# A change to a kernel

A Trainium2 kernel in raw Bass. Each change is traced through the code before it is run; then its result is given, and at the end why.

## The inputs

From the reference program:

~~~python
kernel_name = 'mk_adaln_d1_jaxref_r4_969ac7'
_drawn_inputs = setup_inputs
def setup_inputs(seed: int=0):
    np.random.seed(seed)
    _w = jnp.asarray
    def _L0_attn_setup():
        import jax, jax.numpy as jnp
        import numpy as np
        HIDDEN = 512
        NUM_HEADS = 16
        HEAD_DIM = HIDDEN // NUM_HEADS
        RANK = 64
        BATCH = 1
        SEQ = 512
        key = jax.random.key(seed)
        k1, k2, k3, k4, k5 = jax.random.split(key, 5)
        s_in = 0.02
        return {'hidden_states': jax.random.normal(k1, (BATCH, SEQ, HIDDEN), jnp.float32), 'Wq': jax.random.normal(k2, (RANK, HIDDEN), jnp.float32) * s_in, 'Wk': jax.random.normal(k3, (RANK, HIDDEN), jnp.float32) * s_in, 'Wv': jax.random.normal(k4, (HIDDEN, HIDDEN), jnp.float32) * s_in, 'Wo': jax.random.normal(k5, (HIDDEN, HIDDEN), jnp.float32) * s_in}
    _L0_attn_in = _L0_attn_setup()
    def _L0_ffn_setup():
        import math
        import jax, jax.numpy as jnp
        import numpy as np
        DIM = 512
        RANK = 8
        B, T = (4, 1024)
        def _orthogonal(key, n):
            a = jax.random.normal(key, (n, n), dtype=jnp.float32)
            q, r = jnp.linalg.qr(a)
            q = q * jnp.sign(jnp.diagonal(r))[None, :]
            return q
        key = jax.random.key(seed)
        kx, kf = jax.random.split(key)
        x = jax.random.normal(kx, (B, T, DIM), dtype=jnp.float32)
        fkeys = jax.random.split(kf, RANK)
        factors = jnp.stack([_orthogonal(fkeys[r], DIM) * (r + 1) ** (-0.5) for r in range(RANK)])
        bias = jnp.zeros((DIM,), dtype=jnp.float32)
        return {'x': x, 'factors': factors, 'bias': bias}
    _L0_ffn_in = _L0_ffn_setup()
    _L0_c = _w((lambda *s: np.random.randn(*s).astype(np.float32) * 0.05)(4, 512))
    _L0_wmod = _w((lambda *s: np.random.randn(*s).astype(np.float32) * 0.05)(512, 6 * 512) * 512 ** (-0.5))
    _d = {'L0_attn_hidden_states': _L0_attn_in['hidden_states'], 'L0_attn_Wq': _L0_attn_in['Wq'], 'L0_attn_Wk': _L0_attn_in['Wk'], 'L0_attn_Wv': _L0_attn_in['Wv'], 'L0_attn_Wo': _L0_attn_in['Wo'], 'L0_ffn_factors': _L0_ffn_in['factors'], 'L0_ffn_bias': _L0_ffn_in['bias'], 'L0_c': _L0_c, 'L0_wmod': _L0_wmod}
    _x0 = _d['L0_attn_hidden_states']
    _d['L0_attn_hidden_states'] = jax.random.normal(jax.random.fold_in(jax.random.key(seed), 1), (4, 1024, 512), dtype=_x0.dtype)
    del _x0
    return _d
def setup_inputs(seed=0):
    import zlib
    import numpy as np
    out = dict(_drawn_inputs(seed))
    spreads = {'L0_ffn_bias': (0.0, 0.877)}
    factors = {'L0_attn_Wq': 7.96, 'L0_attn_Wk': 7.449, 'L0_attn_Wv': 7.243, 'L0_attn_Wo': 7.234}
    for name, (base, spread) in spreads.items():
        noise = np.random.default_rng([zlib.crc32(name.encode()), seed]).standard_normal(out[name].shape)
        drawn = base * np.exp(spread * noise) if base else spread * noise
        out[name] = jnp.asarray(drawn.astype(out[name].dtype))
    for name, factor in factors.items():
        out[name] = (out[name] * factor).astype(out[name].dtype)
    return out
~~~

## The kernel

This version passes the check below. Parts that the changes do not touch are left out, as marked.

~~~python
from contextlib import ExitStack
import concourse.bass as bass
from concourse import mybir
F32 = mybir.dt.float32
F32R = mybir.dt.float32r
ACT = mybir.ActivationFunctionType
ALU = mybir.AluOpType
AX_X = mybir.AxisListType.X
P = 128
EPS = 1e-5
GATE_STEPS = 4
GATE_FLOOR = 0.25
SA, CA, GA, SB, CB, GB = range(6)
def adaln_block(nc, x, wqk_t, wv, wo_t, factors, bias, c_t, wmod, out):
    tokens, D = x.shape
    B = c_t.shape[1] // (D // P)
    C = D // P
    TB = tokens // B // P
    T = tokens // P
    PAIRS, PB = T // 2, TB // 2
    KEYS = TB * P
    R = wqk_t.shape[1] // 2
    NF = factors.shape[0]
    HALF = TB // 2
    NS = 3
# ... lines 26 to 29 left out
    gate_rows = nc.dram_tensor("gate_rows", [2, B, D], F32, kind="Internal").ap()
    with ExitStack() as ctx:
        def sb(name, shape, dt=F32, stack=ctx):
            return stack.enter_context(nc.sbuf_tensor(name, shape, dt))
        def bank(name, columns=D):
            return ctx.enter_context(nc.psum_tensor(name, [P, columns], F32))
        def sem(name):
            return ctx.enter_context(nc.semaphore(name))
# ... lines 38 to 56 left out
        bias_bc = sb("bias_bc", [P, D])
        wvo_hi = sb("wvo_hi", [P, C, D], F32R)
        wvo_lo = sb("wvo_lo", [P, C, D], F32R)
        wqk_hi = sb("wqk_hi", [P, C, 2 * R], F32R)
        wqk_lo = sb("wqk_lo", [P, C, 2 * R], F32R)
        xn = sb("xn", [P, D])
# ... lines 63 to 65 left out
        qk_hi = sb("qk_hi", [P, PB, 2 * P], F32R)
        qk_lo = sb("qk_lo", [P, PB, 2 * P], F32R)
        k_both = sb("k_both", [P, 2 * PB, 2 * P], F32R)
# ... lines 69 to 76 stand in the diff
            wmod_1 = sb("wmod_1", [P, C, 2 * D], F32, setup)
            wmod_2 = sb("wmod_2", [P, C, 2 * D], F32, setup)
# ... lines 79 to 84 stand in the diff
        v_hi = sb("v_hi", [P, 2 * TB, D], F32R)
        v_lo = sb("v_lo", [P, 2 * TB, D], F32R)
        pt_hi = sb("pt_hi", [P, TB, P], F32R)
        pt_lo = sb("pt_lo", [P, TB, P], F32R)
        probs = sb("probs", [P, KEYS])
        qs_hi = sb("qs_hi", [P, 2 * P], F32R)
        qs_lo = sb("qs_lo", [P, 2 * P], F32R)
        h2_hi = sb("h2_hi", [P, C, P], F32R)
        h2_lo = sb("h2_lo", [P, C, P], F32R)
        f_hi = sb("f_hi", [P, C, D], F32R)
        f_lo = sb("f_lo", [P, C, D], F32R)
        x2n = sb("x2n", [P, D])
        attn = sb("attn", [P, D])
        ffn = sb("ffn", [P, D])
        h2_f = sb("h2_f", [P, C, P])
        ps_s = bank("ps_s", KEYS)
        ps_t = [bank("ps_t0"), bank("ps_t1")]
        ps_v = bank("ps_v")
# ... lines 103 to 118 stand in the diff
        mod_acc = sem("mod_acc")
        rows_done = sem("rows_done")
        mod_tps = sem("mod_tps")
        mod_t_done = sem("mod_t_done")
        wvo_acc, wvo_hi_done, wvo_lo_done = sem("wvo_acc"), sem("wvo_hi_done"), sem("wvo_lo_done")
        wqk_hi_done, wqk_lo_done = sem("wqk_hi_done"), sem("wqk_lo_done")
        f_added, f_hi_done, f_lo_done = sem("f_added"), sem("f_hi_done"), sem("f_lo_done")
        sp_passed, dve_passed, pool_passed = sem("sp_passed"), sem("dve_passed"), sem("pool_passed")
        stats1_done, mv1_done, ve1_done, rstd1_done, nmr1_done = (
            sem(n) for n in ("stats1_done", "mv1_done", "ve1_done", "rstd1_done", "nmr1_done"))
        xn_done, xt_ps, h_f_done, h_hi_done, h_lo_done = (
            sem(n) for n in ("xn_done", "xt_ps", "h_f_done", "h_hi_done", "h_lo_done"))
        v_acc, v_hi_done, v_lo_done = sem("v_acc"), sem("v_hi_done"), sem("v_lo_done")
        qk_acc, qk_hi_done, qk_lo_done, k_hi_done, k_lo_done = (
            sem(n) for n in ("qk_acc", "qk_hi_done", "qk_lo_done", "k_hi_done", "k_lo_done"))
        qs_hi_done, qs_lo_done = sem("qs_hi_done"), sem("qs_lo_done")
        s_acc, max_done, exp_done = sem("s_acc"), sem("max_done"), sem("exp_done")
        pt_ps, pt_hi_done, pt_lo_done, o_acc = (
            sem(n) for n in ("pt_ps", "pt_hi_done", "pt_lo_done", "o_acc"))
        rden_done, attn_done, x1_done = sem("rden_done"), sem("attn_done"), sem("x1_done")
        stats2_done, mv2_done, ve2_done, rstd2_done, nmr2_done = (
            sem(n) for n in ("stats2_done", "mv2_done", "ve2_done", "rstd2_done", "nmr2_done"))
        x2n_done, h2_ps, h2_f_done, h2_hi_done, h2_lo_done = (
            sem(n) for n in ("x2n_done", "h2_ps", "h2_f_done", "h2_hi_done", "h2_lo_done"))
        y_acc, ffn_done, gated_done, y_done = sem("y_acc"), sem("ffn_done"), sem("gated_done"), sem("y_done")
# ... lines 144 to 146 left out
        def wait_alone(eng, passed, semaphore, value):
            eng.wait_ge(semaphore, value)
            eng.sem_inc(passed, 1)
        def batch_of(pair):
            return (pair >> 2) & (B - 1)
# ... lines 152 to 155 left out
        def _(sp):
            def load_x(pair):
                if not isinstance(pair, int) or pair > 0:
                    wait_alone(sp, sp_passed, x_loaded, pair * 16)
                slot = (pair & (2 * PB - 1)) * 2
                sp.dma_start(x_ring[:, bass.ds(slot, 2), :], x_pairs[pair]).then_inc(x_loaded, 16)
            def store_pair(pair):
                wait_alone(sp, sp_passed, y_done, 2 * pair + 2)
                if not isinstance(pair, int) or pair > 0:
# ... lines 165 to 194 stand in the diff
                load_x(pair + 2 * PB)
            turn_over(0)
            with sp.Fori(1, PAIRS - 2 * PB) as pair:
                turn_over(pair)
            with sp.Fori(PAIRS - 2 * PB, PAIRS - 1) as pair:
                store_pair(pair)
            last = PAIRS - 1
            for u in range(2):
                sp.wait_ge(y_done, 2 * last + u + 1)
                sp.dma_start(out_pairs[last][:, u], x_ring[:, 2 * TB - 2 + u, :]).then_inc(last_stored, 16)
            sp.wait_ge(y_stored, last * 16)
            sp.wait_ge(last_stored, 32)
        @block.tensor
        def _(pe):
            def three(acc, a, b, first, last):
                (a_hi, a_lo), (b_hi, b_lo) = a, b
                nc.tensor.matmul(acc, a_hi, b_lo, start=first, stop=False)
                nc.tensor.matmul(acc, a_lo, b_hi, start=False, stop=False)
                return nc.tensor.matmul(acc, a_hi, b_hi, start=False, stop=last)
            def transposes(acc, source, n, base=0):
                for i in range(n):
                    last = nc.tensor.transpose(acc[:, P * i:P * (i + 1)],
# ... lines 217 to 224 stand in the diff
                last.then_inc(mod_acc, 1)
            def modulation_columns(vectors):
# ... lines 227 to 233 stand in the diff
                pe.wait_ge(xn_done, q + 1)
                wait(pe, h_f_done, q)
                transposes(ps_t[1], xn, C).then_inc(xt_ps, 1)
            def project_values(q, u):
                pe.wait_ge(h_lo_done, q + 1)
                wait(pe, v_lo_done, q)
                for k in range(C):
                    h = [part[:, k, P * u:P * (u + 1)] for part in (h_hi, h_lo)]
                    last = three(ps_v[:], h, (wvo_hi[:, k, :], wvo_lo[:, k, :]), k == 0, k == C - 1)
                last.then_inc(v_acc, 1)
            def project_qk(pair):
                wait(pe, qk_lo_done, pair)
                for k in range(C):
                    last = three(ps_qk[:, 0:2 * P], (wqk_hi[:, k, :], wqk_lo[:, k, :]),
                                 (h_hi[:, k, :], h_lo[:, k, :]), k == 0, k == C - 1)
                last.then_inc(qk_acc, 1)
            def scores(t, u, pair):
                pe.wait_ge(qs_hi_done, pair + 1)
                pe.wait_ge(qs_lo_done, pair + 1)
                pe.wait_ge(k_hi_done, (pair >> 2) * PB + PB)
                pe.wait_ge(k_lo_done, (pair >> 2) * PB + PB)
                wait(pe, exp_done, t)
                first = ((pair >> 2) & 1) * PB
                for n in range(2):
                    keys = k_both[:, bass.ds(first + 2 * n, 2), :]
                    acc = ps_s[:, D * n:D * (n + 1)]
                    nc.tensor.matmul(acc, qs_lo[:, P * u:P * (u + 1)], keys, start=True, stop=False)
                    last = nc.tensor.matmul(acc, qs_hi[:, P * u:P * (u + 1)], keys, start=False, stop=True)
                last.then_inc(s_acc, 1)
            def transpose_probs(t, prep):
                pe.wait_ge(exp_done, t + 1)
                wait(pe, h2_f_done, t - 1)
                transposes(ps_t[0], probs, HALF).then_inc(pt_ps, 1)
                if prep:
                    pe.wait_ge(h_f_done, t + TB + 1)
                wait(pe, pt_lo_done, 2 * t)
                transposes(ps_t[1], probs, HALF, HALF).then_inc(pt_ps, 1)
            def transpose_h2(t):
# ... lines 272 to 284 stand in the diff
            def feed_forward(t):
                pe.wait_ge(h2_lo_done, t + 1)
                wait(pe, ffn_done, t)
                for k in range(C):
# ... lines 289 to 349 stand in the diff
            step(PAIRS - PB - 1, 0)
            step(PAIRS - PB - 1, 1, next_x=False)
            with pe.Fori(PAIRS - PB, PAIRS - 1) as g:
                for u in range(2):
# ... lines 354 to 359 stand in the diff
        @block.scalar
        def _(act):
            def rounded(to, source):
                return nc.scalar.activation(to, source, ACT.Identity)
            def modulate(to, source, b, v):
                for k in range(C):
                    last = nc.scalar.activation(to[:, k, :], source[:, P * k:P * (k + 1)], ACT.Identity,
                                                scale=mod_t[:, b, v + 1, k:k + 1], bias=mod_t[:, b, v, k:k + 1])
                return last
            def normalize_x(q, u):
                act.wait_ge(nmr1_done, q + 1)
                wait(act, xt_ps, q)
                nc.scalar.activation(xn[:], x_ring[:, q & (2 * TB - 1), :], ACT.Identity,
                                     scale=rstd1[:, u:u + 1], bias=nmr1[:, u:u + 1]).then_inc(xn_done, 1)
            def modulate_x(q, b):
                act.wait_ge(xt_ps, q + 1)
                wait(act, h_lo_done, q)
                modulate(h_f, ps_t[1], b, 0).then_inc(h_f_done, 1)
            def values(q):
                act.wait_ge(v_acc, q + 1)
                rounded(v_hi[:, q & (2 * TB - 1), :], ps_v[:]).then_inc(v_hi_done, 1)
            def qk(pair):
                act.wait_ge(qk_acc, pair + 1)
                rounded(qk_hi[:, pair & (PB - 1), :], ps_qk[:, 0:2 * P]).then_inc(qk_hi_done, 1)
                rounded(k_both[0:R, pair & (2 * PB - 1), :], ps_qk[R:2 * R, 0:2 * P]).then_inc(k_hi_done, 1)
            def pair_q(pair):
                act.wait_ge(qk_hi_done, pair + 1)
                wait(act, s_acc, 2 * pair)
                source = full(qk_hi[0:R, pair & (PB - 1), :])
                rounded(qs_hi[0:R, :], source)
                rounded(qs_hi[R:2 * R, :], source).then_inc(qs_hi_done, 1)
# ... lines 391 to 394 left out
            def probs_parts(t):
                for half in range(2):
                    act.wait_ge(pt_ps, 2 * t + half + 1)
                    rounded(pt_hi[:, HALF * half:HALF * (half + 1), :],
                            ps_t[half][:]).then_inc(pt_hi_done, 1)
            def normalize_x1(t, u):
                act.wait_ge(nmr2_done, t + 1)
                wait(act, h2_ps, t)
                nc.scalar.activation(x2n[:], x_ring[:, t & (2 * TB - 1), :], ACT.Identity,
                                     scale=rstd2[:, u:u + 1], bias=nmr2[:, u:u + 1]).then_inc(x2n_done, 1)
            def modulate_x1(t, b):
# ... lines 406 to 420 stand in the diff
                    exponentials(t + 1, 1 - u)
                    if u == 0 and not last_pair:
# ... lines 423 to 459 stand in the diff
            step(PAIRS - PB - 1, 0, next_norm=False)
            step(PAIRS - PB - 1, 1, next_x=False, next_norm=False)
            with act.Fori(PAIRS - PB, PAIRS - 1) as g:
                for u in range(2):
# ... lines 464 to 469 stand in the diff
            def rest(to, whole, hi):
                return nc.vector.tensor_tensor(to, whole, full(hi), ALU.subtract)
            def x_stats(q, u):
                nc.vector.bn_stats(stats1[:, u, :], x_ring[:, q & (2 * TB - 1), :]).then_inc(stats1_done, 1)
                wait_alone(dve, dve_passed, stats1_done, q + 1)
                nc.vector.bn_aggr(mv1[:, u, :], stats1[:, u, :]).then_inc(mv1_done, 1)
            def h_parts(q, pair, u):
                dve.wait_ge(h_f_done, q + 1)
                wait(dve, qk_acc, pair)
                here = slice(P * u, P * (u + 1))
                nc.vector.tensor_copy(h_hi[:, :, here], h_f[:]).then_inc(h_hi_done, 1)
                dve.wait_ge(h_hi_done, q + 1)
                rest(h_lo[:, :, here], h_f[:], h_hi[:, :, here]).then_inc(h_lo_done, 1)
            def values(q):
                dve.wait_ge(v_hi_done, q + 1)
                slot = q & (2 * TB - 1)
                rest(v_lo[:, slot, :], ps_v[:], v_hi[:, slot, :]).then_inc(v_lo_done, 1)
            def qk(pair):
                dve.wait_ge(qk_hi_done, pair + 1)
                slot = pair & (PB - 1)
                dve.wait_ge(k_hi_done, pair + 1)
                rest(qk_lo[:, slot, :], ps_qk[:, 0:2 * P], qk_hi[:, slot, :]).then_inc(qk_lo_done, 1)
                dve.wait_ge(qk_lo_done, pair + 1)
                nc.vector.tensor_copy(k_both[R:2 * R, pair & (2 * PB - 1), :],
                                      full(qk_lo[R:2 * R, slot, :])).then_inc(k_lo_done, 1)
            def pair_q(pair):
                dve.wait_ge(qk_lo_done, pair + 1)
                wait(dve, s_acc, 2 * pair)
                source = full(qk_lo[0:R, pair & (PB - 1), :])
# ... lines 499 to 510 left out
            def h2_parts(t):
                dve.wait_ge(h2_f_done, t + 1)
                nc.vector.tensor_copy(h2_hi[:], h2_f[:]).then_inc(h2_hi_done, 1)
                dve.wait_ge(h2_hi_done, t + 1)
                rest(h2_lo[:], h2_f[:], h2_hi[:]).then_inc(h2_lo_done, 1)
            def add_attention(t, u, b):
# ... lines 517 to 520 left out
                nc.vector.scalar_tensor_tensor(out=attn[:], in0=ps_o[:], scalar=rden[:, u:u + 1],
                                               in1=gates[:, 0, b, :], op0=ALU.mult,
                                               op1=ALU.mult).then_inc(attn_done, 1)
                dve.wait_ge(attn_done, t + 1)
                tile = x_ring[:, t & (2 * TB - 1), :]
                nc.vector.tensor_tensor(tile, attn[:], tile, ALU.add).then_inc(x1_done, 1)
                wait_alone(dve, dve_passed, x1_done, t + 1)
                nc.vector.bn_stats(stats2[:, u, :], tile).then_inc(stats2_done, 1)
                wait_alone(dve, dve_passed, stats2_done, t + 1)
                nc.vector.bn_aggr(mv2[:, u, :], stats2[:, u, :]).then_inc(mv2_done, 1)
            def ffn_out(t):
                dve.wait_ge(y_acc, t + 1)
# ... lines 533 to 560 stand in the diff
            dve.wait_ge(silu_steps, 1)
            nc.vector.reciprocal(silu_den[:], silu_den[:]).then_inc(silu_steps, 1)
            dve.wait_ge(silu_steps, 2)
            nc.vector.tensor_tensor(silu_c[:], c_sb[:], silu_den[:], ALU.mult).then_inc(silu_steps, 1)
            dve.wait_ge(x_loaded, 16)
            x_stats(0, 0)
# ... lines 567 to 576 stand in the diff
                dve.wait_ge(rows_done, rows[0] + 2)
                nc.vector.tensor_tensor(gate, acc, sign, ALU.mult).then_inc(rows_done, 1)
                dve.wait_ge(rows_done, rows[0] + 3)
                nc.vector.scalar_tensor_tensor(out=gate, in0=gate, scalar=GATE_FLOOR, in1=sign,
                                               op0=ALU.max, op1=ALU.mult).then_inc(rows_done, 1)
                rows[0] += GATE_STEPS
            def columns(n):
                dve.wait_ge(mod_tps, n + 1)
                for i in range(2):
# ... lines 586 to 630 stand in the diff
            step(PAIRS - PB - 1, 0, next_norm=False)
            step(PAIRS - PB - 1, 1, next_x=False, next_norm=False)
# ... lines 633 to 641 stand in the diff
        def _(pool):
            def inverse_std(count, u, mv, ve, rstd, nmr, mv_done, ve_done, rstd_done, nmr_done):
                wait_alone(pool, pool_passed, mv_done, count)
# ... lines 645 to 648 left out
                wait_alone(pool, pool_passed, rstd_done, count)
                nc.gpsimd.tensor_scalar(nmr[:, one], mv[:, u, 0:1], rstd[:, one], -1.0,
                                        ALU.mult, ALU.mult).then_inc(nmr_done, 1)
            def of_x(q, u):
                inverse_std(q + 1, u, mv1, ve1, rstd1, nmr1, mv1_done, ve1_done, rstd1_done, nmr1_done)
            def of_x1(t, u):
                inverse_std(t + 1, u, mv2, ve2, rstd2, nmr2, mv2_done, ve2_done, rstd2_done, nmr2_done)
            def result(t, b):
                pool.wait_ge(ffn_done, t + 1)
                nc.gpsimd.tensor_tensor(ffn[:], ffn[:], gates[:, 1, b, :], ALU.mult).then_inc(gated_done, 1)
# ... lines 659 to 671 stand in the diff
                                    pattern=[[-1, P]], channel_multiplier=1).then_inc(ident_set, 1)
            pool.wait_ge(consts_set, 1)
            of_x(0, 0)
            of_x(1, 1)
            pool.wait_ge(f0_loaded, 16)
            def add_factor(i):
                pool.wait_ge(stage_loaded[i % NS], 16 * (i // NS + 1))
                wait(pool, f_added, i - 1)
                half = f_sum[:, 2 * (i % 2):2 * (i % 2) + 2, :]
                nc.gpsimd.tensor_tensor(half, half, f_stage[:, i % NS], ALU.add).then_inc(f_added, 1)
            for q in range(2, TB + 2):
                if 2 * q - 3 < 2 * (NF - 1):
# ... lines 684 to 705 stand in the diff
           L0_ffn_bias, L0_c, L0_wmod):
    import numpy as np
# ... lines 708 to 712 left out
    laid_out = [
        hidden.reshape(batch * seq, dim),
        np.concatenate([np.asarray(L0_attn_Wq), np.asarray(L0_attn_Wk)]).T,
        np.asarray(L0_attn_Wv),
        np.asarray(L0_attn_Wo).T,
# ... lines 718 to 727 left out
    args.append(nc.dram_tensor("result", (batch * seq, dim), F32, kind="ExternalOutput").ap())
# ... lines 729 to 731 left out
~~~

## The check

Each version is built for the chip and then run in the instruction-level simulator with its race detector on. The run must end, and the outputs must be finite and agree with the reference within bounds. A version can fail by a data race, a semaphore race, a deadlock, NaN or inf, wrong values, a read of memory that it has not written, or a refusal by the build. The simulator fills memory that was never written with NaN and refuses most reads of bytes that still belong to an earlier tile.

## Change 1, to the kernel above

~~~diff
--- before.py
+++ after.py
@@ -69,8 +69,7 @@
         gates = sb("gates", [P, 2, B, D])
         mod_rows = gates[0:B].rearrange("b a c d -> b (a c) d")
         with ExitStack() as setup:
-            sb("under_x", [P, 10, D], F32, setup)
-            f_stage = sb("f_stage", [P, NS, 2, D], F32, setup)
+            sb("under_x", [P, 2 * TB, D], F32, setup)
             sb("under_v_hi", [P, TB, D], F32, setup)
             wmod_0 = sb("wmod_0", [P, C, 2 * D], F32, setup)
             sb("under_v_lo", [P, TB, D], F32, setup)
@@ -79,6 +78,10 @@
             wqk_raw = sb("wqk_raw", [P, C, 2 * R], F32, setup)
             wv_raw = sb("wv_raw", [P, C, D], F32, setup)
             wo_raw = sb("wo_raw", [P, C, D], F32, setup)
+        with ExitStack() as setup:
+            sb("under_stage", [P, 3 * TB + 2, D], F32, setup)
+            f_stage = sb("f_stage", [P, NS, 2, D], F32, setup)
+            sb("under_sum", [P, TB + C, D], F32, setup)
             f_sum = sb("f_sum", [P, C, D], F32, setup)
         wmod_sb = [wmod_0, wmod_1, wmod_2]
         x_ring = sb("x_ring", [P, 2 * TB, D])
@@ -103,16 +106,20 @@
         ps_o = bank("ps_o")
         ps_y = bank("ps_y")
         ps_qk = bank("ps_qk")
-        mod_banks = [ps_s[:, 0:D], ps_s[:, D:], ps_s[:, 0:D], ps_s[:, D:], ps_o[:], ps_y[:]]
+        mod_banks = [ps_s[:, 0:D], ps_s[:, D:], ps_o[:], ps_y[:], ps_o[:], ps_y[:]]
+        row_of = [0, 1, 2, 4, 5, 6]
         wvo_banks = [ps_v, ps_o, ps_y, ps_qk]
-        c_loaded, wqk_loaded, bias_loaded, wv_loaded, wo_loaded, f0_loaded = (
-            sem(n) for n in ("c_loaded", "wqk_loaded", "bias_loaded", "wv_loaded", "wo_loaded", "f0_loaded"))
-        wmod_loaded = [sem(f"wmod_loaded{i}") for i in range(3)]
+        c_loaded, wqk_loaded, bias_loaded, f0_loaded = (
+            sem(n) for n in ("c_loaded", "wqk_loaded", "bias_loaded", "f0_loaded"))
+        wmod_loaded = [[sem(f"wmod_loaded{i}_{k}") for k in range(C)] for i in range(3)]
+        wv_loaded = [sem(f"wv_loaded{k}") for k in range(C)]
+        wo_loaded = [sem(f"wo_loaded{k}") for k in range(C)]
         stage_loaded = [sem(f"stage_loaded{i}") for i in range(NS)]
         x_loaded = sem("x_loaded")
         y_stored = sem("y_stored")
         last_stored = sem("last_stored")
-        gates_stored, gates_loaded = sem("gates_stored"), sem("gates_loaded")
+        gate_stored = [sem("ga_stored"), sem("gb_stored")]
+        gate_loaded = [sem("ga_loaded"), sem("gb_loaded")]
         consts_set = sem("consts_set")
         ident_set = sem("ident_set")
         silu_exp, silu_steps = sem("silu_exp"), sem("silu_steps")
@@ -165,30 +172,46 @@
                     wait_alone(sp, sp_passed, y_stored, pair * 16)
                 slot = (pair & (2 * PB - 1)) * 2
                 sp.dma_start(out_pairs[pair], x_ring[:, bass.ds(slot, 2), :]).then_inc(y_stored, 16)
+            def load_rows(to, source, k, loaded):
+                sp.dma_start(to[:, k, :], source[P * k:P * (k + 1), :]).then_inc(loaded[k], 16)
             def load_wmod(i):
-                sp.dma_start(wmod_sb[i][:], wmod[:, 2 * D * i:2 * D * (i + 1)].rearrange(
-                    "(c p) n -> p c n", p=P)).then_inc(wmod_loaded[i], 16)
+                for k in range(C):
+                    load_rows(wmod_sb[i], wmod[:, 2 * D * i:2 * D * (i + 1)], k, wmod_loaded[i])
+            def spread_gate(i, vector):
+                sp.dma_start(gate_rows[i], mod_rows[:, row_of[vector], :]).then_inc(gate_stored[i], 16)
+                sp.wait_ge(gate_stored[i], 16)
+                sp.dma_start(gates[:, i].rearrange("p b d -> p (b d)"), gate_rows[i].rearrange(
+                    "b d -> (b d)").partition_broadcast(P)).then_inc(gate_loaded[i], 16)
             sp.dma_start(c_sb[:].rearrange("p c b -> p (c b)"), c_t).then_inc(c_loaded, 16)
             load_wmod(0)
             load_x(0)
-            sp.dma_start(wv_raw[:], wv.rearrange("(c p) n -> p c n", p=P)).then_inc(wv_loaded, 16)
-            sp.dma_start(wo_raw[:], wo_t.rearrange("(c p) n -> p c n", p=P)).then_inc(wo_loaded, 16)
             sp.dma_start(wqk_raw[:], wqk_t.rearrange("(c p) n -> p c n", p=P)).then_inc(wqk_loaded, 16)
+            for k in range(C):
+                load_rows(wv_raw, wv, k, wv_loaded)
+                load_rows(wo_raw, wo_t, k, wo_loaded)
+            load_x(1)
             load_wmod(1)
-            load_x(1)
+            load_x(2)
+            load_x(3)
             load_wmod(2)
-            load_x(2)
             sp.dma_start(bias_bc[:], bias.partition_broadcast(P)).then_inc(bias_loaded, 16)
+            load_x(4)
+            load_x(5)
+            sp.wait_ge(mod_acc, SB + 1)
             sp.dma_start(f_sum[:], factors[0].rearrange("(c p) n -> p c n", p=P)).then_inc(f0_loaded, 16)
-            load_x(3)
-            load_x(4)
             for i in range(2 * (NF - 1)):
+                if i == NS:
+                    sp.wait_ge(rows_done, 2 + GATE_STEPS)
+                    sp.wait_ge(mod_tps, 1)
+                    spread_gate(0, GA)
                 wait(sp, f_added, i - NS + 1)
                 src = factors[1 + i // 2].rearrange("(h c p) n -> h p c n", h=2, p=P)[i % 2]
                 sp.dma_start(f_stage[:, i % NS], src).then_inc(stage_loaded[i % NS], 16)
-            sp.wait_ge(f_added, 2 * (NF - 1))
-            for pair in range(5, 2 * PB):
-                load_x(pair)
+            load_x(6)
+            load_x(7)
+            sp.wait_ge(rows_done, 4 + 2 * GATE_STEPS)
+            sp.wait_ge(mod_tps, 2)
+            spread_gate(1, GB)
             def turn_over(pair):
                 store_pair(pair)
                 wait_alone(sp, sp_passed, y_stored, pair * 16 + 16)
@@ -217,8 +240,8 @@
                                                source[:, P * (base + i):P * (base + i + 1)], ident[:])
                 return last
             def modulation(v):
-                pe.wait_ge(wmod_loaded[v // 2], 16)
                 for k in range(C):
+                    pe.wait_ge(wmod_loaded[v // 2][k], 16)
                     last = nc.tensor.matmul(mod_banks[v][0:B, :], silu_c[:, k, :],
                                             wmod_sb[v // 2][:, k, D * (v % 2):D * (v % 2 + 1)],
                                             start=(k == 0), stop=(k == C - 1))
@@ -227,7 +250,7 @@
                 for i, v in enumerate(vectors):
                     for k in range(C):
                         at = (i * C + k) * B
-                        last = nc.tensor.transpose(ps_t[0][:, at:at + B], mod_rows[:, v, P * k:P * (k + 1)],
+                        last = nc.tensor.transpose(ps_t[0][:, at:at + B], mod_rows[:, row_of[v], P * k:P * (k + 1)],
                                                    ident[0:B, 0:B])
                 last.then_inc(mod_tps, 1)
             def transpose_x(q):
@@ -272,13 +295,15 @@
                 pe.wait_ge(x2n_done, t + 1)
                 pe.wait_ge(pt_lo_done, 2 * t + 3)
                 transposes(ps_t[0], x2n, C).then_inc(h2_ps, 1)
-            def attend(t, g):
+            def attend(t, g, between=None):
                 pe.wait_ge(v_lo_done, (g >> 2) * TB + TB)
                 wait(pe, attn_done, t)
                 first = ((g >> 2) & 1) * TB
                 for j in range(TB):
                     if j % HALF == 0:
                         pe.wait_ge(pt_lo_done, 2 * t + 1 + j // HALF)
+                    if j == HALF and between is not None:
+                        transpose_h2(between)
                     v = [part[:, first + j, :] for part in (v_hi, v_lo)]
                     last = three(ps_o[:], (pt_hi[:, j, :], pt_lo[:, j, :]), v, j == 0, j == TB - 1)
                 last.then_inc(o_acc, 1)
@@ -289,61 +314,64 @@
                     last = three(ps_y[:], (h2_hi[:, k, :], h2_lo[:, k, :]),
                                  (f_hi[:, k, :], f_lo[:, k, :]), k == 0, k == C - 1)
                 last.then_inc(y_acc, 1)
-            def step(g, u, prep=True, next_x=True, following=True, before=True):
+            def prep_pair(pair):
+                for u in range(2):
+                    if u:
+                        pe.wait_ge(h_lo_done, 2 * pair + 2)
+                        project_qk(pair)
+                    transpose_x(2 * pair + u + 1)
+                    project_values(2 * pair + u, u)
+            def step(g, u, prep=True, next_x=True, following=True, older=2):
                 t = 2 * g + u
                 transpose_probs(t, prep)
+                if older == 2:
+                    feed_forward(t - 2)
                 if prep:
+                    if u:
+                        pe.wait_ge(h_lo_done, t + TB + 1)
+                        project_qk(g + PB)
                     project_values(t + TB, u)
-                    if u:
-                        project_qk(g + PB)
                 if following:
                     scores(t + 1, 1 - u, g + u)
-                if before:
-                    transpose_h2(t - 1)
                 if next_x:
                     pe.wait_ge(pt_lo_done, 2 * t + 2)
                     transpose_x(t + TB + 1)
-                attend(t, g)
-                if before:
-                    feed_forward(t - 1)
+                attend(t, g, t - 1 if older else None)
             pe.wait_ge(silu_steps, 3)
             modulation(SA)
             modulation(CA)
             pe.wait_ge(ident_set, 2)
+            transpose_x(0)
             pe.wait_ge(rows_done, 2)
             modulation_columns((SA, CA))
-            pe.wait_ge(wv_loaded, 16)
-            pe.wait_ge(wo_loaded, 16)
-            for m in range(C):
-                for k in range(C):
+            for k in range(C):
+                pe.wait_ge(wv_loaded[k], 16)
+                pe.wait_ge(wo_loaded[k], 16)
+                for m in range(C):
                     last = nc.tensor.matmul(wvo_banks[m][:], wv_raw[:, k, P * m:P * (m + 1)], wo_raw[:, k, :],
                                             start=(k == 0), stop=(k == C - 1))
-                last.then_inc(wvo_acc, 1)
+                    if k == C - 1:
+                        last.then_inc(wvo_acc, 1)
+            pe.wait_ge(wqk_lo_done, 1)
+            pe.wait_ge(wvo_lo_done, C)
+            prep_pair(0)
             modulation(GA)
             modulation(SB)
-            pe.wait_ge(wvo_lo_done, C)
+            with pe.Fori(1, PB) as pair:
+                prep_pair(pair)
+            scores(0, 0, 0)
+            pe.wait_ge(rows_done, 3 + GATE_STEPS)
             modulation(CB)
             modulation(GB)
             pe.wait_ge(mod_t_done, 2)
             pe.wait_ge(rows_done, 4 + GATE_STEPS)
             modulation_columns((SB, CB))
+            pe.wait_ge(mod_t_done, 4)
             pe.wait_ge(rows_done, 4 + 2 * GATE_STEPS)
-            pe.wait_ge(wqk_lo_done, 1)
-            transpose_x(0)
-            def prep_pair(pair):
-                for u in range(2):
-                    transpose_x(2 * pair + u + 1)
-                    project_values(2 * pair + u, u)
-                    if u:
-                        project_qk(pair)
-            prep_pair(0)
-            with pe.Fori(1, PB) as pair:
-                prep_pair(pair)
-            scores(0, 0, 0)
-            step(0, 0, before=False)
+            step(0, 0, older=0)
+            step(0, 1, older=1)
             pe.wait_ge(f_hi_done, C)
             pe.wait_ge(f_lo_done, C)
-            step(0, 1)
             with pe.Fori(1, PAIRS - PB - 1) as g:
                 for u in range(2):
                     step(g, u)
@@ -354,6 +382,7 @@
                     step(g, u, prep=False, next_x=False)
             step(PAIRS - 1, 0, prep=False, next_x=False)
             step(PAIRS - 1, 1, prep=False, next_x=False, following=False)
+            feed_forward(T - 2)
             pe.wait_ge(x2n_done, T)
             transposes(ps_t[0], x2n, C).then_inc(h2_ps, 1)
             feed_forward(T - 1)
@@ -406,15 +435,15 @@
                 act.wait_ge(h2_ps, t + 1)
                 wait(act, h2_lo_done, t)
                 modulate(h2_f, ps_t[0], b, 2).then_inc(h2_f_done, 1)
-            def step(g, u, prep=True, next_x=True, next_norm=True, following=True, before=True, last_pair=False):
+            def step(g, u, prep=True, next_x=True, next_norm=True, following=True, older=2, last_pair=False):
                 t = 2 * g + u
                 probs_parts(t)
+                if prep and u:
+                    qk(g + PB)
+                if older:
+                    normalize_x1(t - 1, 1 - u)
                 if prep:
                     values(t + TB)
-                    if u:
-                        qk(g + PB)
-                if before:
-                    modulate_x1(t - 1, batch_of(g - 1 + u))
                 if next_x:
                     modulate_x(t + TB + 1, batch_of(g + u + PB))
                 if following:
@@ -423,37 +452,38 @@
                         pair_q(g + 1)
                 if next_norm:
                     normalize_x(t + TB + 2, u)
-                normalize_x1(t, u)
+                if older:
+                    modulate_x1(t - 1, batch_of(g - 1 + u))
+            def prep_pair(pair):
+                for u in range(2):
+                    q = 2 * pair + u
+                    if u:
+                        qk(pair)
+                    modulate_x(q + 1, batch_of(pair + u))
+                    normalize_x(q + 2, u)
+                    values(q)
             act.wait_ge(c_loaded, 16)
             nc.scalar.activation(silu_den[:], c_sb[:], ACT.Exp, scale=-1.0).then_inc(silu_exp, 1)
+            normalize_x(0, 0)
+            act.wait_ge(wqk_loaded, 16)
+            rounded(wqk_hi[:], wqk_raw[:]).then_inc(wqk_hi_done, 1)
+            act.wait_ge(mod_t_done, 2)
+            modulate_x(0, 0)
+            normalize_x(1, 1)
             for m in range(C):
                 act.wait_ge(wvo_acc, m + 1)
                 rounded(wvo_hi[:, m, :], wvo_banks[m][:]).then_inc(wvo_hi_done, 1)
-            act.wait_ge(wqk_loaded, 16)
-            rounded(wqk_hi[:], wqk_raw[:]).then_inc(wqk_hi_done, 1)
-            normalize_x(0, 0)
-            act.wait_ge(mod_t_done, 2)
-            modulate_x(0, 0)
-            normalize_x(1, 1)
-            def prep_pair(pair):
-                for u in range(2):
-                    q = 2 * pair + u
-                    modulate_x(q + 1, batch_of(pair + u))
-                    normalize_x(q + 2, u)
-                    values(q)
-                    if u:
-                        qk(pair)
             prep_pair(0)
             with act.Fori(1, PB) as pair:
                 prep_pair(pair)
             pair_q(0)
             exponentials(0, 0)
-            act.wait_ge(mod_t_done, 4)
+            step(0, 0, older=0)
             act.wait_ge(f_added, 2 * (NF - 1))
             for k in range(C):
                 rounded(f_hi[:, k, :], f_sum[:, k, :]).then_inc(f_hi_done, 1)
-            step(0, 0, before=False)
-            step(0, 1)
+            act.wait_ge(mod_t_done, 4)
+            step(0, 1, older=1)
             with act.Fori(1, PAIRS - PB - 1) as g:
                 for u in range(2):
                     step(g, u)
@@ -464,6 +494,7 @@
                     step(g, u, prep=False, next_x=False, next_norm=False)
             step(PAIRS - 1, 0, prep=False, next_x=False, next_norm=False, last_pair=True)
             step(PAIRS - 1, 1, prep=False, next_x=False, next_norm=False, following=False)
+            normalize_x1(T - 1, 1)
             modulate_x1(T - 1, B - 1)
         @block.vector
         def _(dve):
@@ -533,28 +564,38 @@
                 wait(dve, y_done, t)
                 nc.vector.scalar_tensor_tensor(out=ffn[:], in0=ps_y[:], scalar=FSCALE, in1=bias_bc[:],
                                                op0=ALU.mult, op1=ALU.add).then_inc(ffn_done, 1)
-            def step(g, u, prep=True, next_x=True, next_norm=True, following=True, before=True, last_pair=False):
+            def step(g, u, prep=True, next_x=True, next_norm=True, following=True, older=2, last_pair=False):
                 t = 2 * g + u
                 probs_rests(t)
+                if older == 2:
+                    ffn_out(t - 2)
                 if prep:
-                    values(t + TB)
                     if u:
                         qk(g + PB)
+                    values(t + TB)
                 if following:
                     row_max(t + 1, 1 - u)
                     if u == 0 and not last_pair:
                         pair_q(g + 1)
-                if before:
-                    h2_parts(t - 1)
-                if next_x:
-                    h_parts(t + TB + 1, g + u + PB, 1 - u)
                 if next_norm:
                     if u == 0:
                         wait_alone(dve, dve_passed, x_loaded, 16 * (g + PB + 2))
                     x_stats(t + TB + 2, u)
+                if next_x:
+                    h_parts(t + TB + 1, g + u + PB, 1 - u)
+                if older:
+                    h2_parts(t - 1)
                 add_attention(t, u, batch_of(g))
-                if before:
-                    ffn_out(t - 1)
+            def prep_pair(pair):
+                for u in range(2):
+                    q = 2 * pair + u
+                    if u:
+                        qk(pair)
+                    if u == 0:
+                        wait_alone(dve, dve_passed, x_loaded, 16 * (pair + 2))
+                    x_stats(q + 2, u)
+                    h_parts(q + 1, pair + u, 1 - u)
+                    values(q)
             nc.vector.memset(minus_half[:], -0.5).then_inc(consts_set, 1)
             dve.wait_ge(silu_exp, 1)
             nc.vector.tensor_scalar(silu_den[:], silu_den[:], 1.0, None, ALU.add).then_inc(silu_steps, 1)
@@ -567,10 +608,12 @@
             x_stats(1, 1)
             rows = [0]
             def row(v):
-                nc.vector.tensor_copy(mod_rows[:, v, :], mod_banks[v][0:B, :]).then_inc(rows_done, 1)
+                dve.wait_ge(mod_acc, v + 1)
+                nc.vector.tensor_copy(mod_rows[:, row_of[v], :], mod_banks[v][0:B, :]).then_inc(rows_done, 1)
                 rows[0] += 1
             def gate_row(v):
-                acc, sign, gate = mod_banks[v][0:B, :], mod_rows[:, GB + 1 + (v == GB), :], mod_rows[:, v, :]
+                dve.wait_ge(mod_acc, v + 1)
+                acc, gate, sign = mod_banks[v][0:B, :], mod_rows[:, row_of[v], :], mod_rows[:, row_of[v] + 1, :]
                 nc.vector.tensor_scalar(sign, acc, 0.0, 2.0, ALU.is_ge, ALU.mult).then_inc(rows_done, 1)
                 dve.wait_ge(rows_done, rows[0] + 1)
                 nc.vector.tensor_scalar(sign, sign, -1.0, None, ALU.add).then_inc(rows_done, 1)
@@ -586,45 +629,32 @@
                     source = ps_t[0][:, i * C * B:(i + 1) * C * B].rearrange("p (c b) -> p b c", b=B)
                     nc.vector.tensor_scalar(mod_t[:, :, 2 * n + i, :], source, float(i), None,
                                             ALU.add).then_inc(mod_t_done, 1)
-            for v in (SA, CA):
-                dve.wait_ge(mod_acc, v + 1)
-                row(v)
+            row(SA)
+            row(CA)
             columns(0)
+            dve.wait_ge(wqk_hi_done, 1)
+            rest(wqk_lo[:], wqk_raw[:], wqk_hi[:]).then_inc(wqk_lo_done, 1)
+            h_parts(0, 0, 0)
             for m in range(C):
                 dve.wait_ge(wvo_hi_done, m + 1)
                 rest(wvo_lo[:, m, :], wvo_banks[m][:], wvo_hi[:, m, :]).then_inc(wvo_lo_done, 1)
-            dve.wait_ge(wqk_hi_done, 1)
-            rest(wqk_lo[:], wqk_raw[:], wqk_hi[:]).then_inc(wqk_lo_done, 1)
-            for v in (GA, SB, CB, GB):
-                dve.wait_ge(mod_acc, v + 1)
-                if v in (GA, GB):
-                    gate_row(v)
-                else:
-                    row(v)
-            columns(1)
-            h_parts(0, 0, 0)
-            def prep_pair(pair):
-                for u in range(2):
-                    q = 2 * pair + u
-                    h_parts(q + 1, pair + u, 1 - u)
-                    if u == 0:
-                        wait_alone(dve, dve_passed, x_loaded, 16 * (pair + 2))
-                    x_stats(q + 2, u)
-                    values(q)
-                    if u:
-                        qk(pair)
             prep_pair(0)
+            gate_row(GA)
+            row(SB)
             with dve.Fori(1, PB) as pair:
                 prep_pair(pair)
             pair_q(0)
             row_max(0, 0)
+            row(CB)
+            columns(1)
+            gate_row(GB)
+            dve.wait_ge(gate_loaded[0], 16)
+            dve.wait_ge(bias_loaded, 16)
+            step(0, 0, older=0)
             for k in range(C):
                 dve.wait_ge(f_hi_done, k + 1)
                 rest(f_lo[:, k, :], f_sum[:, k, :], f_hi[:, k, :]).then_inc(f_lo_done, 1)
-            dve.wait_ge(gates_loaded, 16)
-            dve.wait_ge(bias_loaded, 16)
-            step(0, 0, before=False)
-            step(0, 1)
+            step(0, 1, older=1)
             with dve.Fori(1, PAIRS - PB - 1) as g:
                 for u in range(2):
                     step(g, u)
@@ -633,9 +663,9 @@
             with dve.Fori(PAIRS - PB, PAIRS - 1) as g:
                 for u in range(2):
                     step(g, u, prep=False, next_x=False, next_norm=False)
-            last = PAIRS - 1
-            step(last, 0, prep=False, next_x=False, next_norm=False, last_pair=True)
-            step(last, 1, prep=False, next_x=False, next_norm=False, following=False)
+            step(PAIRS - 1, 0, prep=False, next_x=False, next_norm=False, last_pair=True)
+            step(PAIRS - 1, 1, prep=False, next_x=False, next_norm=False, following=False)
+            ffn_out(T - 2)
             h2_parts(T - 1)
             ffn_out(T - 1)
         @block.gpsimd
@@ -659,13 +689,13 @@
                 pool.wait_ge(gated_done, t + 1)
                 tile = x_ring[:, t & (2 * TB - 1), :]
                 nc.gpsimd.tensor_tensor(tile, ffn[:], tile, ALU.add).then_inc(y_done, 1)
-            def step(g, u, next_norm=True, before=True):
+            def step(g, u, next_norm=True, older=2):
                 t = 2 * g + u
+                if older == 2:
+                    result(t - 2, batch_of(g - 1))
                 if next_norm:
                     of_x(t + TB + 2, u)
                 of_x1(t, u)
-                if before:
-                    result(t - 1, batch_of(g - 1 + u))
             nc.gpsimd.memset(ident[:], 0.0).then_inc(ident_set, 1)
             pool.wait_ge(ident_set, 1)
             nc.gpsimd.affine_select(out=ident[:], in_=ident[:], compare_op=ALU.not_equal, fill=1.0, base=0,
@@ -684,22 +714,16 @@
                     add_factor(2 * q - 4)
                     add_factor(2 * q - 3)
                 of_x(q, q % 2)
-            pool.wait_ge(rows_done, 4 + 2 * GATE_STEPS)
-            pool.wait_ge(mod_tps, 2)
-            pool.dma_start(gate_rows[0], mod_rows[:, GA, :]).then_inc(gates_stored, 16)
-            pool.dma_start(gate_rows[1], mod_rows[:, GB, :]).then_inc(gates_stored, 16)
-            pool.wait_ge(gates_stored, 32)
-            pool.dma_start(gates[:].rearrange("p a b d -> p (a b d)"), gate_rows.rearrange(
-                "a b d -> (a b d)").partition_broadcast(P)).then_inc(gates_loaded, 16)
-            pool.wait_ge(gates_loaded, 16)
-            step(0, 0, before=False)
-            step(0, 1)
+            step(0, 0, older=0)
+            step(0, 1, older=1)
+            pool.wait_ge(gate_loaded[1], 16)
             with pool.Fori(1, PAIRS - PB - 1) as g:
                 for u in range(2):
                     step(g, u)
             with pool.Fori(PAIRS - PB - 1, PAIRS) as g:
                 for u in range(2):
                     step(g, u, next_norm=False)
+            result(T - 2, B - 1)
             result(T - 1, B - 1)
 _NAMES = ["x", "wqk_t", "wv", "wo_t", "factors", "bias", "c_t", "wmod"]
 def kernel(L0_attn_hidden_states, L0_attn_Wq, L0_attn_Wk, L0_attn_Wv, L0_attn_Wo, L0_ffn_factors,
~~~

### Trace

**Step 1. The diff, hunk by hunk.**
- Setup memory: `under_x` grows to 2*TB rows. `f_stage` and `f_sum` move into a second stack that reuses the same base.
- Banks and semaphores: `mod_banks` puts GA in `ps_o`, SB in `ps_y`, CB in `ps_o`, GB in `ps_y`. `row_of` is added. Load semaphores are split per k, gate semaphores per gate.
- SP: loads are reordered. `sp.wait_ge(mod_acc, SB + 1)` is placed before the `f_sum` load. `spread_gate` moves here from Pool.
- PE helpers: per-k waits in `modulation`, `row_of` in `modulation_columns`, `between` in `attend`, `prep_pair` moved up, `step` reordered with `older`.
- PE prologue: `transpose_x(0)` is early, the wvo loop is k-outer, and `prep_pair(0)` now precedes GA and SB. The remaining pairs and `scores(0, 0, 0)` precede CB and GB.
- ACT, DVE: the same reordering, with `f_hi`/`f_lo` between the first two steps.
- Pool: gate DMAs are removed, and results lag two tiles. The factor and `of_x` loop stays as it was.

**Step 2. Sizes and the setup overlay.** The shapes give D=512, B=4, C=4, TB=8, T=32, PAIRS=16, PB=4, NF=8, NS=3. In KiB per partition from the stack base, the lasting buffers are `x_ring` 0-32, `v_hi` 32-64, `v_lo` 64-96, `pt_hi` 96-100, `pt_lo` 100-104, `probs` 104-108, `qs_hi` 108-109, `qs_lo` 109-110, `h2_hi` 110-112, `h2_lo` 112-114, `f_hi` 114-122, `f_lo` 122-130.

The first stack has `wmod_0` 48-64, `wmod_1` 80-96, `wmod_2` 96-112, `wqk_raw` 112-114, `wv_raw` 114-122, `wo_raw` 122-130. The second has `f_stage` 52-64 and `f_sum` 88-96.

So `f_sum` lies on rows k=2,3 of `wmod_1`, and `f_stage` lies on `wmod_0`. Does a factor load overwrite weights still in use? `sp.wait_ge(mod_acc, SB + 1)` waits for four modulations (SA, CA, GA, SB), which are all the readers of `wmod_0` and `wmod_1`. Memory is protected; what that wait costs in progress is traced in step 4.

**Step 3. Prologue up to `prep_pair(0)`.** SP issues the loads of c, wmod 0, x 0, wqk, wv, wo, x 1, wmod 1, x 2 and on. Each `load_x` waits only on earlier x loads, so SP arrives at the `mod_acc` wait by itself.

PE does SA and CA, so `mod_acc` becomes 2. `transpose_x(0)` needs `xn_done` 1. ACT supplies it from `normalize_x(0, 0)`, which needs `nmr1_done` 1. Pool's `of_x(0, 0)` gives that, and `of_x(1, 1)` gives 2.

DVE's `row(SA)` and `row(CA)` raise `rows_done` to 2, and `columns(0)` raises `mod_t_done` to 2. ACT continues with `modulate_x(0, 0)` and `normalize_x(1, 1)`, bringing `xn_done` to 2.

The k-outer wvo loop keeps four accumulation groups open, one each in `ps_v`, `ps_o`, `ps_y` and `ps_qk`. Could one group's start clear another's bits? The Trainium skill's PSUM page confines that clear to a single bank, and these are four different banks. PE then passes `wqk_lo_done` and `wvo_lo_done` 4, since ACT and DVE produce both with no further input.

**Step 4. `prep_pair(0)`, by hand.** For u=0, `transpose_x(1)` needs `xn_done` 2, which is present. `project_values(0, 0)` needs `h_lo_done` 1, given by DVE's `h_parts(0, 0, 0)`.

For u=1, `pe.wait_ge(h_lo_done, 2)` is met: ACT's `modulate_x(1, ...)` runs, and DVE's `x_stats(2, 0)` needs `x_loaded` 32, which SP has issued. `project_qk(0)` follows.

Next is `transpose_x(2 * pair + u + 1)` = `transpose_x(2)`, which executes `pe.wait_ge(xn_done, q + 1)` with value 3. Who raises it? ACT's `normalize_x(q + 2, u)` at q=0 is `normalize_x(2, 0)`, behind `act.wait_ge(nmr1_done, q + 1)`, value 3. Only Pool's `of_x(2, 0)` gives the third increment.

Pool's order is `of_x(0, 0)`, `of_x(1, 1)`, `pool.wait_ge(f0_loaded, 16)`, then the loop from q=2. At q=2 the test 2*2-3=1 < 14 holds, so `add_factor(0)` and `add_factor(1)` also come before `of_x(2, 0)`.

Who raises `f0_loaded`? The `f_sum` DMA on SP, issued after `sp.wait_ge(mod_acc, SB + 1)`, value 4. `mod_acc` is 2. The third and fourth increments come from `modulation(GA)` and `modulation(SB)`, which PE issues after `prep_pair(0)`.

**Step 5. Closing the cycle.** PE stands at `xn_done` >= 3, inside `prep_pair(0)`. ACT stands at `nmr1_done` >= 3. Pool stands at `f0_loaded` >= 16. SP stands at `mod_acc` >= 4, and PE alone can supply that, after the wait where it stands.

Is there another source? The printed increment of `mod_acc` is the one at the end of `modulation`. Can PE run ahead? The Trainium skill's tensor-engine page allows only weight loads to be pulled ahead, while matmuls stay in program order; GA's matmuls sit behind an unmet wait in the same stream.

ACT cannot even finish `prep_pair(0)` at u=0: it stops at `normalize_x(2, 0)`, before `values(0)`. DVE then stops in `values(0)` at `v_hi_done` 1. PE still reaches `transpose_x(2)`, or stops sooner: its `project_qk(0)` needs only `h_lo_done` 2, which DVE delivers from `h_parts(1, 0, 1)` before `values(0)`. In every order GA is unreached. The old code loaded `f_sum` with no wait on `mod_acc`, so the cycle is new and independent of timing.

**Step 6. The moved CB and GB.** `scores(0, 0, 0)` waits for `qs_hi_done` and `qs_lo_done`, so ACT and DVE write 108-110 before `modulation(CB)` reads `wmod_2` row k=3, at 108-112. CB's columns there are 0-511, exactly the bytes of `qs_hi` and `qs_lo`. Nothing on ACT or DVE waits on `wmod_loaded[2]`. `exponentials(0, 0)` also writes `probs` over row k=2 while PE may be reading CB or GB weights. That is a second fault, an unordered access and wrong scale values, but it lies behind `prep_pair(0)`.

**Step 7. The rest, briefly.** `spread_gate(0, GA)` waits `rows_done` 6, which is SA, CA and four gate steps; the count agrees. PE's wait of 3+GATE_STEPS = 7 adds SB, and also agrees. The `v_hi` slots 10-15 over `f_stage` are first written at g=1, after ACT's wait on `f_added` 14. Rows q=12-15 of `v_lo` over `f_sum` come at g=2, after the `f_lo` rests on the same engine and PE's `f_lo_done` wait. No other cycle needs following, since none of this code is reached.

**Step 8. Weighing.** Two faults stand. The wait cycle PE, ACT, Pool, SP, PE is certain on every schedule and is met in the first pair of the prologue. The `wmod_2` overlap comes later and would be a data race if the run got that far. No unordered access was found before the cycle. The forecast is that the run stops with its engines waiting on each other.

Verdict before the run: it deadlocks (chance of passing: 2 in 100).

### Result

The version deadlocked.

~~~text
DeadlockException: Deadlock detected!
simulate(): machine quiescent with 6 timeline(s) still parked — deadlock:
  Core 0: PL waits for SP, SP waits for PE, PE waits for ACT, ACT waits for PL.
  The program has branches, so an instruction said to be still to come may never run.
  Core 0: PL is stuck at I-3456 (EventSemaphore, just before kernel.py:711): f0_loaded (Sem103) is 0 and must be >= 16. SP I-92 (DMACopy, kernel.py:201) would add 16, but SP is stuck at it.
  Core 0: SP is stuck at I-92 (DMACopy, kernel.py:201): mod_acc (Sem138) is 2 and must be >= 4. PE I-356 (Matmult, kernel.py:245) would add 1, but comes 21 instructions after I-330, where PE is stuck; 3 more instructions would add to it.
  Core 0: PE is stuck at I-330 (EventSemaphore, just before kernel.py:239): xn_done (Sem158) is 2 and must be >= 3. ACT I-1691 (Activation, kernel.py:401) would add 1, but comes 1 instruction after I-1690, where ACT is stuck; 7 more instructions would add to it.
  Core 0: ACT is stuck at I-1690 (EventSemaphore, just before kernel.py:401): nmr1_done (Sem157) is 2 and must be >= 3. PL I-3467 (TensorScalarPtr, kernel.py:680) would add 1, but comes 7 instructions after I-3456, where PL is stuck; 11 more instructions would add to it.
  Core 0: DVE is stuck at I-2694 (TensorTensor, kernel.py:502): v_hi_done (Sem164) is 0 and must be >= 1. ACT I-1693 (Activation, kernel.py:392) would add 1, but comes 2 instructions after I-1690, where ACT is stuck; 9 more instructions would add to it.
~~~

## Trying a fix

Steps 4 and 5: PL at `f0_loaded` 0, SP at `mod_acc` 2 of 4, PE at `xn_done` 2 of 3, ACT at `nmr1_done` 2 of 3. `of_x(2, 0)` and `of_x(3, 1)` must precede Pool's factor work; step 6's overlap is cured by moving `wmod_2` under `f_hi`/`f_lo`.

~~~diff
--- before.py
+++ after.py
@@ -75,8 +75,8 @@
             sb("under_v_lo", [P, TB, D], F32, setup)
             wmod_1 = sb("wmod_1", [P, C, 2 * D], F32, setup)
-            wmod_2 = sb("wmod_2", [P, C, 2 * D], F32, setup)
             wqk_raw = sb("wqk_raw", [P, C, 2 * R], F32, setup)
             wv_raw = sb("wv_raw", [P, C, D], F32, setup)
             wo_raw = sb("wo_raw", [P, C, D], F32, setup)
+            wmod_2 = sb("wmod_2", [P, C, 2 * D], F32, setup)
         with ExitStack() as setup:
             sb("under_stage", [P, 3 * TB + 2, D], F32, setup)
@@ -704,4 +704,6 @@
             of_x(0, 0)
             of_x(1, 1)
+            of_x(2, 0)
+            of_x(3, 1)
             pool.wait_ge(f0_loaded, 16)
             def add_factor(i):
@@ -714,5 +716,6 @@
                     add_factor(2 * q - 4)
                     add_factor(2 * q - 3)
-                of_x(q, q % 2)
+                if q < TB:
+                    of_x(q + 2, q % 2)
             step(0, 0, older=0)
             step(0, 1, older=1)
~~~

`of_x(2, 0)` lets PE reach GA and SB; `of_x(3, 1)` is needed too, since `add_factor(3)` waits for the gate spread behind DVE's `prep_pair(0)`. The loop still covers tiles 4 to 9. `wmod_2` now occupies 114-130 KiB, first overwritten after `step(0, 0)`, and the stack total stays 130 KiB. A fault in the reordered steady state, which the deadlock hid, remains the main risk; a walk through its waits found none. Chance of passing: 85 in 100.

The patched version passed the check.

The pass confirms that the patched order ends with right outputs; the patched version was not run on a chip. The `of_x` change and the `wmod_2` move were not run apart, so the run does not prove that the move was needed. The tries' "must precede Pool's factor work" is too wide: `of_x(3, 1)` need only precede `add_factor(3)`. The patch cures the cycle and keeps the reordering.

## Why change 1 failed

The deciding rule comes from the code: each stream runs in order, and an increment behind a wait comes only after that wait is met. The Trainium skill's TensorE page lets only weight loads move ahead, so a chip would hang too (not run). In the passing kernel the `f_sum` load had no `mod_acc` wait, and CB and GB were read before `prep_pair(0)`, hence before `probs` and the `qs` buffers were written.

The trace in hindsight. The forecast was right. Steps 4 and 5 decided it, and they hold: the message names the same four engines. The overlays, the 14 factor halves and the `rows_done` values 6 and 7 agree when recounted. Step 7 is wrong that rows q=12-15 of `v_lo` all come at g=2: 12 and 13 do, while 14 and 15 come at g=3. The order it argues from still holds.

Step 7 stopped looking for cycles, so the one through `add_factor(3)` went unseen: its stage load waits for `rows_done` 6, which needs DVE's `prep_pair(0)` and so `of_x(3, 1)`. Step 6's fault lay behind the deadlock and was never reached in the failing version. The patched version lacks it: `wmod_2` lies at 114-130 KiB, clear of `probs` and the two `qs` buffers. The deadlock result settles the first wait cycle only.

To carry over. When a load gains a wait on another engine's progress, or the work it waits for is moved later, follow every consumer of the load in its own stream: anything queued behind the consumer's wait must not be needed by the work that the load waits for. After one cycle is found, recheck the same loop for the next trip.
